# A change to a kernel

A Trainium2 kernel in raw Bass. Each change is traced through the code before it is run; then its result is given, and at the end why.

## The inputs

From the reference program:

~~~python
kernel_name = 'mk_adj_resnorm_d4_adj_r2_419e8f'
~~~

The reference program's inputs, by name, type and shape:

~~~text
x: float32 [64, 128, 256]
adj: float32 [64, 128, 128]
nodemask: bool [64, 128]
L0_gnn_W_qkv: float32 [256, 1536]
L0_gnn_W_out: float32 [512, 256]
L0_gnn_b_out: float32 [256]
L1_gnn_W1: float32 [512, 256]
L1_gnn_b1: float32 [512]
L1_gnn_gamma: float32 [512]
L1_gnn_beta: float32 [512]
L1_gnn_W2: float32 [256, 512]
L1_gnn_b2: float32 [256]
L2_gnn_Wv: float32 [256, 256]
L2_gnn_bv: float32 [256]
L2_gnn_aw: float32 [512, 1]
L2_gnn_ab: float32 [1]
L2_gnn_Wk: float32 [3, 256, 256]
L2_gnn_bk: float32 [3, 256]
L3_gnn_W: float32 [256, 512]
~~~

## The kernel

This version passes the check below. Parts that the changes do not touch are left out, as marked.

~~~python
from contextlib import ExitStack
import concourse.bass as bass
from concourse import mybir
F32 = mybir.dt.float32
F32R = mybir.dt.float32r
BF16 = mybir.dt.bfloat16
U8 = mybir.dt.uint8
ALU = mybir.AluOpType
ACT = mybir.ActivationFunctionType
AX_X = mybir.AxisListType.X
AX_XY = mybir.AxisListType.XY
P = 128
# ... lines 13 to 21 left out
def gnn_stack_kernel(nc, x, adj, nodemask, W_qkv, W_out, b_out, W1, b1, gamma, beta, W2, b2,
                     Wv, bv, aw, ab, Wk, bk, W3, out):
    NG, N, D = x.shape
    G = 2
    ITERS = NG // G
    DC = D // P
    INNER = HEADS * DH
# ... lines 29 to 31 left out
    QKB = 2 * INNER // P
    SCALE = float(DH) ** -0.5
    VX = DH + 1
    assert N == P and D == 256 and DHID == 512 and INNER == 512 and QKB == 8
    ctx = ExitStack()
    with ctx:
# ... lines 38 to 40 left out
        place = [arena_base]
        def at(name, shape, dt=F32, keep=True):
            size = 1
            for n in shape[1:]:
                size *= n
            size *= {F32: 4, F32R: 4, BF16: 2, U8: 1}[dt]
            t = nc.alloc_sbuf_tensor_at(name, shape, dt, offset=place[0])
            place[0] += (size + 31) // 32 * 32
            assert place[0] <= arena_base + free - 32, (name, place[0])
            return t
        def pair(name, shape):
            return at(name + "_hi", shape, F32R), at(name + "_lo", shape, F32R)
        ident = at("ident", [P, P])
        wqk = pair("wqk", [P, DC, 2, HEADS, DH])
        wvo = pair("wvo", [P, DC, INNER + D])
        wout = pair("wout", [P, IC, D])
        w1t = pair("w1t", [P, DC, DHID])
        w2t = pair("w2t", [P, HC, D])
        wk01 = pair("wk01", [P, DC, 2, D])
        wk2 = pair("wk2", [P, DC, D + 2])
        wi = pair("wi", [P, DC, P])
        w3t = pair("w3t", [P, DC, 2, D])
        bout_bc = at("bout_bc", [P, D])
        b1_bc = at("b1_bc", [P, DHID])
        b2_bc = at("b2_bc", [P, D])
        bk_bc = at("bk_bc", [P, D])
        bw_bc = at("bw_bc", [P, D])
        mask33 = at("mask33", [P, NG])
        gate_c = at("gate_c", [P, 1])
        mask_ab = at("mask_ab", [P, 4])
        mhalf = at("mhalf", [P, 1])
        eps_c = at("eps_c", [P, 1])
        vext = at("vext", [P, G, HEADS, VX])
        z2 = pair("z2", [P, G, D + 2])
        wone = at("wone", [P, G, 2])
        mrow_l = at("mrow_l", [P, G, P], BF16)
        mrow_r = at("mrow_r", [P, G, P], BF16)
        xin = at("xin", [P, G, D])
# ... lines 79 to 85 stand in the diff
        aT = pair("aT", [P, G, P])
        HT = at("HT", [P, G, P])
        BHT = at("BHT", [P, G, P])
        DHn = at("DHn", [P, G, P])
# ... lines 90 to 98 stand in the diff
        osb = at("osb", [P, HEADS, DH])
        oT = pair("oT", [P, G, IC, P])
        ys0 = at("ys0", [P, G, D])
        ysb = at("ysb", [P, G, D])
        x1 = at("x1", [P, G, D])
        x2 = at("x2", [P, G, D])
        x3 = at("x3", [P, G, D])
        xout = at("xout", [P, G, D])
        resid = at("resid", [P, G, D])
        x1_twice = at("x1_twice", [P, G, D])
        axT = pair("axT", [P, G, DC, P])
        hid = at("hid", [P, G, DHID])
        hT = pair("hT", [P, G, HC, P])
        z01 = at("z01", [P, G, 2, D])
        e1 = at("e1", [P, G, P])
        e2 = at("e2", [P, G, P])
        al = at("al", [P, G, P])
        alT = pair("alT", [P, G, P])
        yv = at("yv", [P, G, D])
        yT = pair("yT", [P, G, D])
        za = at("za", [P, G, D])
        zb = pair("zb", [P, G, D])
        m33 = at("m33", [P, G])
        cnt = at("cnt", [P, G])
        Be = at("Be", [P, G])
        degf = at("degf", [P, G])
        degb = at("degb", [P, G])
        dcol = at("dcol", [P, G, 2])
        dpos = at("dpos", [P, G])
        dsafe = at("dsafe", [P, G])
        drec = at("drec", [P, G])
        Dn = at("Dn", [P, G])
        rA = at("rA", [P, G])
        m8 = at("m8", [P, G, HEADS])
        rl = at("rl", [P, G, 2, HEADS // 2])
        sj = at("sj", [P, G, 2])
        den = at("den", [P, G])
        rden = at("rden", [P, G])
        NORM0, NORMH, NORM1, NORM2, NORM3 = range(5)
# ... lines 138 to 144 stand in the diff
        wout_raw = at("wout_raw", [P, IC, D])
        w1_raw = at("w1_raw", [P, HC, D])
        w2_raw = at("w2_raw", [P, DC, DHID])
        w3_raw = at("w3_raw", [P, DC, 2 * D])
        wk_raw = at("wk_raw", [P, 3, DC, D])
        wv2_raw = at("wv2_raw", [P, DC, D])
        aw_bc = at("aw_bc", [P, 2, D])
        bv_bc = at("bv_bc", [P, D])
        ab_bc = at("ab_bc", [P, 1])
        bk_raw = at("bk_raw", [P, 3, D])
        gamma_c = at("gamma_c", [P, HC])
        beta_c = at("beta_c", [P, HC])
        beta_bc = at("beta_bc", [P, HC, P])
        wvT = at("wvT", [P, IC, D])
        w2T_raw = at("w2T_raw", [P, HC, D])
        prod = at("prod", [P, 2, DC, D])
        wji = at("wji", [P, 2, DC])
        bprod = at("bprod", [P, 2, D])
# ... lines 163 to 169 stand in the diff
            return ctx.enter_context(nc.semaphore(name))
        ld_wqkv, ld_wout, ld_w1, ld_w2, ld_w3, ld_wk, ld_wv, ld_gate, ld_vec, ld_mask, ld_gb = (
            sem(n) for n in ("ld_wqkv", "ld_wout", "ld_w1", "ld_w2", "ld_w3", "ld_wk", "ld_wv", "ld_gate",
                             "ld_vec", "ld_mask", "ld_gb"))
        ident_ok = sem("ident_ok")
        pool_const = sem("pool_const")
        set_flat = sem("set_flat")
        set_maskf = sem("set_maskf")
        set_beta = sem("set_beta")
        set_prod = sem("set_prod")
        set_wji = sem("set_wji")
        set_pe = sem("set_pe")
# ... lines 182 to 187 stand in the diff
            sem("pe_" + n) for n in ("adjT", "xT0", "qk", "D", "v", "vo", "DHT", "AT", "S", "PT", "PV", "OT", "y0"))
        (act_adjT, act_xT0, act_gate, act_qk, act_v, act_vo, act_DHT, act_AT, act_exp, act_PT, act_OT,
         act_gT, act_adjTb, act_mrow, act_mbc) = (
            sem("act_" + n) for n in ("adjT", "xT0", "gate", "qk", "v", "vo", "DHT", "AT", "exp", "PT", "OT",
                                        "gT", "adjTb", "mrow", "mbc"))
        (dve_xT0, dve_HT, dve_wone, dve_m33, dve_Be, dve_Dn, dve_DH, dve_vo, dve_sub, dve_O, dve_OT, dve_y0, dve_mv0,
         dve_deg, dve_x1) = (sem("dve_" + n) for n in ("xT0", "HT", "wone", "m33", "Be", "Dn", "DH", "vo", "sub", "O", "OT", "y0",
                                                "mv0", "deg", "x1"))
        (pool_resid0, pool_BHT, pool_gate, pool_gT, pool_rs0) = (
            sem("pool_" + n) for n in ("resid0", "BHT", "gate", "gT", "rs0"))
        (pe_ax, pe_h, pe_hT, pe_y1, pe_xT2, pe_Z01, pe_Z2, pe_si, pe_T1, pe_T2, pe_xT3, pe_Z3, pe_T3) = (
            sem("pe_" + n) for n in ("ax", "h", "hT", "y1", "xT2", "Z01", "Z2", "si", "T1", "T2", "xT3", "Z3", "T3"))
        (act_ax, act_relu, act_hT, act_xT2, act_Z01, act_Z2, act_E, act_Y, act_xT3, act_za, act_zb,
         act_u, act_aT, act_x1, act_al) = (
            sem("act_" + n) for n in ("ax", "relu", "hT", "xT2", "Z01", "Z2", "E", "Y", "xT3", "za", "zb", "u",
                                        "aT", "x1", "al"))
        (dve_ax, dve_hb, dve_mvh, dve_hT, dve_mv1, dve_xT2, dve_Z2, dve_sj, dve_al, dve_Y, dve_Yl, dve_o2,
         dve_mv2, dve_xT3, dve_zb, dve_o3, dve_mv3, dve_hn, dve_x2, dve_x3,
         dve_alw) = (
            sem("dve_" + n) for n in ("ax", "hb", "mvh", "hT", "mv1", "xT2", "Z2", "sj", "al", "Y", "Yl", "o2",
                                      "mv2", "xT3", "zb", "o3", "mv3", "hn", "x2", "x3",
                                      "alw"))
        (pool_resid1, pool_rsh, pool_rs1, pool_rs2, pool_aT, pool_z0, pool_Yl, pool_out) = (
            sem("pool_" + n) for n in ("resid1", "rsh", "rs1", "rs2", "aT", "z0", "Yl", "out"))
        dve_fstep, dve_bstep, pool_fstep, pool_bstep = (
            sem(n) for n in ("dve_fstep", "dve_bstep", "pool_fstep", "pool_bstep"))
        DVE_FSTEPS, DVE_BSTEPS, POOL_FSTEPS, POOL_BSTEPS = 7 + 3 * G, 4 + 9 * G, 1 + G, 2 + 4 * G
        class Steps:
            def __init__(self, eng, counter, i, per_group):
                self.eng, self.counter, self.i, self.per_group, self.n = eng, counter, i, per_group, 0
# ... lines 218 to 221 left out
            def wait(self, n):
                self.eng.wait_ge(self.counter, self.i * self.per_group + n)
# ... lines 224 to 233 left out
        SET_WVT, SET_W2T, SET_W1, SET_W3, SET_WVO, SET_BW, SET_MASK = 1, 2, 3, 4, 5, 6, 7
        FIRST_FROM_PSUM = len(splits)
        for c in range(DC):
            splits.append((PS[:, 2 + c, :], w1t[0][:, c], w1t[1][:, c], None, (set_pe, SET_W1)))
        for c in range(DC):
            splits.append((PS[:, 4 + c, :].rearrange("p (t o) -> p t o", t=2), w3t[0][:, c], w3t[1][:, c], None,
                           (set_pe, SET_W3)))
        FIRST_FROM_SBUF = len(splits)
        splits.append((wout_raw[:], wout[0][:], wout[1][:], None, (ld_wout, 16)))
        for k in range(2):
            splits.append((wk_raw[:, k], wk01[0][:, :, k, :], wk01[1][:, :, k, :], None, (ld_wk, 48)))
        splits.append((wk_raw[:, 2], wk2[0][:, :, 0:D], wk2[1][:, :, 0:D], None, (ld_wk, 48)))
        FIRST_DERIVED = len(splits)
        splits.append((PS[:, bQ, :].rearrange("p (c d) -> p c d", c=DC), wvo[0][:, :, INNER:], wvo[1][:, :, INNER:],
                       None, (set_pe, SET_WVO)))
        for k in range(HC):
            splits.append((w2T_raw[:, k], w2t[0][:, k], w2t[1][:, k], gamma_c[:, k:k + 1], (set_copy, 2)))
        splits.append((wji[:, 0, :], wk2[0][:, :, D], wk2[1][:, :, D], None, (set_wji, 1)))
        for c in range(DC):
            splits.append((wji[:, 1, c:c + 1].to_broadcast([P, P]), wi[0][:, c, :], wi[1][:, c, :], None,
                           (set_wji, 1)))
        N_SPLITS = len(splits)
        N_COPIES = 4
        N_SMALL = 3
        xg = x.rearrange("g n d -> n g d")
        ag = adj.rearrange("g n m -> n g m")
        og = out.rearrange("g n d -> n g d")
# ... lines 261 to 267 stand in the diff
            eng.wait_ge(ld_vec, 16 * 3)
        dve_past, pool_past = sem("dve_past"), sem("pool_past")
        def settle(eng):
            eng.sem_inc(dve_past if eng is nc.vector else pool_past, 1)
        block = ctx.enter_context(nc.Block())
        @block.sync
        def _(sp):
            sp.dma_start(wqkv_raw[:].rearrange("p c h t d -> p c (h t d)"),
                         W_qkv.rearrange("(c p) n -> p c n", p=P)).then_inc(ld_wqkv, 16)
# ... lines 277 to 282 stand in the diff
            sp.dma_start(bk_raw[:], bk.partition_broadcast(P)).then_inc(ld_gate, 16)
# ... lines 284 to 294 stand in the diff
                sp.wait_ge(dve_deg, i + 1)
                sp.wait_ge(dve_DH, i * G + G)
                sp.wait_ge(pool_resid0, i + 1)
                sp.wait_ge(act_mbc, i + 1)
                sp.wait_ge(act_mrow, i * 2 + 2)
# ... lines 300 to 306 stand in the diff
                used(j + 1)
                load_group(j + 2)
                store_group(j)
            store_group(ITERS - 2)
            store_group(ITERS - 1)
            sp.wait_ge(y_out, 16 * ITERS)
        @block.tensor
        def _(pe):
            def mm3(dst, lhs, rhs, start=True, stop=True):
                pe.matmul(dst, lhs[0], rhs[0], start=start, stop=False)
                pe.matmul(dst, lhs[0], rhs[1], start=False, stop=False)
                return pe.matmul(dst, lhs[1], rhs[0], start=False, stop=stop)
            def both(t, *index):
                return t[0][index], t[1][index]
            A = slice(None)
            def set_up():
                pe.wait_ge(ident_ok, 2)
                pe.wait_ge(set_flat, 1)
                for k in range(IC):
                    for c in range(DC):
                        last = pe.transpose(PS[:, bA + k // 2, (k % 2) * D + c * P:(k % 2) * D + (c + 1) * P],
                                            wv_flat[:, c, k * P:(k + 1) * P], ident[:])
                last.then_inc(set_pe, 1)
                pe.wait_ge(ld_w2, 16)
                for k in range(HC):
                    for c in range(DC):
                        last = pe.transpose(PS[:, bQ + k // 2, (k % 2) * D + c * P:(k % 2) * D + (c + 1) * P],
                                            w2_raw[:, c, k * P:(k + 1) * P], ident[:])
                last.then_inc(set_pe, 1)
                pe.wait_ge(ld_w1, 16)
                for c in range(DC):
                    for k in range(HC):
                        last = pe.transpose(PS[:, 2 + c, k * P:(k + 1) * P], w1_raw[:, k, c * P:(c + 1) * P], ident[:])
                last.then_inc(set_pe, 1)
                pe.wait_ge(ld_w3, 16)
                for c in range(DC):
                    for t in range(2):
                        for o in range(DC):
                            last = pe.transpose(PS[:, 4 + c, t * D + o * P:t * D + (o + 1) * P],
# ... lines 346 to 351 stand in the diff
                        last = pe.matmul(PS[:, bQ, c * D:(c + 1) * D], wvT[:, k, c * P:(c + 1) * P], wout_raw[:, k, :],
                                         start=(k == 0), stop=(k == IC - 1))
                last.then_inc(set_pe, 1)
                pe.wait_ge(set_beta, 1)
                for k in range(HC):
                    last = pe.matmul(PS[:, bR, 0:D], beta_bc[:, k, :], w2T_raw[:, k, :],
# ... lines 358 to 364 stand in the diff
                    pe.wait_ge(dve_o2, j * G + 1)
                for g in range(G):
                    last = pe.transpose(PS[:, bA, g * P:(g + 1) * P], adj_in[:, g, :], ident[:])
                last.then_inc(pe_adjT, 1)
            def xT0_(i):
                pe.wait_ge(x_in, i * 16 + 16)
                pe.wait_ge(dve_O, i * G)
                for c in range(DC):
                    for g in range(G):
                        last = pe.transpose(PS[:, bE, (c * G + g) * P:(c * G + g + 1) * P],
                                            xin[:, g, c * P:(c + 1) * P], ident[:])
                last.then_inc(pe_xT0, 1)
            def qk_(i, k):
                bank = (bC, bD)[k % 2]
                if k == 0:
                    pe.wait_ge(act_xT0, i + 1)
                    pe.wait_ge(dve_xT0, i + 1)
# ... lines 382 to 386 left out
                for m in range(2 * k, 2 * k + 2):
                    t, h = m // 4, 2 * (m % 4)
                    for c in range(DC):
                        last = mm3(PS[:, bank, (m % 2) * G * P:(m % 2 + 1) * G * P],
                                   both(wqk, A, c, t, slice(h, h + 2)), both(xT0, A, c),
                                   start=(c == 0), stop=(c == DC - 1))
                last.then_inc(pe_qk, 1)
            def D_(i):
# ... lines 395 to 398 left out
                for g in range(G):
                    last = pe.matmul(PS[:, bA, 2 * g:2 * g + 2], HT[:, g, :], wone[:, g, :], start=True, stop=True)
                last.then_inc(pe_D, 1)
            def v_(i, g):
                bv_, bo_ = ((bB, bD), (bE, bC))[g]
                for c in range(DC):
                    last = mm3(PS[:, bv_, :], both(xT0, A, c, g), both(wvo, A, c, slice(0, INNER)),
# ... lines 406 to 408 left out
                for c in range(DC):
                    last = mm3(PS[:, bo_, 0:D], both(xT0, A, c, g), both(wvo, A, c, slice(INNER, INNER + D)),
                               start=(c == 0), stop=(c == DC - 1))
                last.then_inc(pe_vo, 1)
            def DHT_(i):
                pe.wait_ge(dve_DH, i * G + G)
                for g in range(G):
                    last = pe.transpose(PS[:, bA, g * P:(g + 1) * P], DHn[:, g, :], ident[:])
                last.then_inc(pe_DHT, 1)
            def AT_(i):
                pe.wait_ge(act_DHT, i + 1)
                pe.wait_ge(pool_BHT, i * G + G)
                for g in range(G):
                    last = pe.matmul(PS[:, bA, g * P:(g + 1) * P], BHT[:, g, :], DHT[:, g, :], start=True, stop=True)
                last.then_inc(pe_AT, 1)
            def S_(i, t):
# ... lines 425 to 429 left out
                banks = ((bB, bD), (bC, bE))[t]
# ... lines 431 to 435 left out
                for k in range(HEADS // 2):
                    for par in range(2):
                        p = par * DH
                        last = pe.matmul(PS[:, banks[par], k * P:(k + 1) * P], qk[p:p + DH, k, t, :],
                                         qk[p:p + DH, QKB // 2 + k, t, :], start=False,
                                         stop=(k == HEADS // 2 - 1), skip_group_check=True)
                last.then_inc(pe_S, 1)
            def PT_(i, t):
                pe.wait_ge(act_exp, i * G + t + 1)
                for h in range(HEADS):
                    last = pe.transpose(PS[:, (bB, bD)[h // 4], (h % 4) * P:(h % 4 + 1) * P], prob[:, t, h, :],
                                        ident[:])
# ... lines 448 to 458 left out
            def OT_(i, t, j):
# ... lines 460 to 462 left out
                for k in range(IC):
                    last = pe.transpose(PS[:, bP, k * P:(k + 1) * P], osb[:, 2 * k:2 * k + 2, :], ident[:])
                last.then_inc(pe_OT, 1)
            def W_(i, t):
# ... lines 467 to 470 left out
                dst = PS[:, (bB, bD)[t], 0:D]
# ... lines 472 to 474 left out
            def ax_(j, g, n):
# ... lines 476 to 479 left out
                for c in range(DC):
                    last = pe.matmul(PS[:, (bP, bA)[g], c * P:(c + 1) * P], x1[:, g, c * P:(c + 1) * P], AT[:, g, :],
# ... lines 482 to 505 left out
            def xT2_(j):
                pe.wait_ge(dve_x2, j * G + G)
                for c in range(DC):
                    for g in range(G):
                        last = pe.transpose(PS[:, bR, (c * G + g) * P:(c * G + g + 1) * P],
                                            x2[:, g, c * P:(c + 1) * P], ident[:])
                last.then_inc(pe_xT2, 1)
            def xT3_(j, g):
                pe.wait_ge(dve_x3, j * G + g + 1)
                for c in range(DC):
                    last = pe.transpose(PS[:, (bQ, bR)[g], c * P:(c + 1) * P], x3[:, g, c * P:(c + 1) * P], ident[:])
                last.then_inc(pe_xT3, 1)
            def Z_(j, g, i):
# ... lines 519 to 527 left out
                for c in range(DC):
                    last = mm3(PS[:, (bQ, bA)[g], 0:D + 2], both(xT2, A, c, g), both(wk2, A, c),
# ... lines 530 to 542 left out
            def T2_(j, g):
                pe.wait_ge(act_Y, j * G + g + 1)
                pe.wait_ge((dve_Yl, pool_Yl)[g], j + 1)
                mm3(PS[:, (bA, bQ)[g], 0:D], both(alT, A, g), both(yT, A, g)).then_inc(pe_T2, 1)
            def Z3_(j, g):
                pe.wait_ge(act_xT3, j * G + g + 1)
                pe.wait_ge(dve_xT3, j * G + g + 1)
                for c in range(DC):
                    last = mm3(PS[:, (bP, bA)[g], :], both(xT2, A, c, g), both(w3t, A, c),
# ... lines 552 to 559 left out
            def group(i, j, n):
# ... lines 561 to 613 left out
                    adjT_(n, j)
                if B:
                    xT3_(j, 0)
                    xT3_(j, 1)
                if L:
                    qk_(n, 0)
                if B:
                    Z3_(j, 0)
                    Z3_(j, 1)
                    T3_(j, 0)
                if F:
                    ax_(i, 0, n)
                if L:
                    qk_(n, 1)
                if B:
                    T3_(j, 1)
                if F:
# ... lines 631 to 637 stand in the diff
                group(j + 1, j, j + 2)
            group(ITERS - 1, ITERS - 2, None)
            group(None, ITERS - 1, None)
        @block.scalar
        def _(act):
            act.dma_start(mask8[:], nodemask).then_inc(ld_mask, 16)
            act.dma_start(beta_c[:], beta.rearrange("(k p) -> p k", p=P), allow_slow_non_contiguous=True).then_inc(ld_gb, 16)
            act.dma_start(gamma_c[:], gamma.rearrange("(k p) -> p k", p=P), allow_slow_non_contiguous=True).then_inc(ld_gb, 16)
            act.dma_start(wv2_raw[:], Wv.rearrange("(c p) n -> p c n", p=P)).then_inc(ld_wv, 16)
            copy = ACT.Copy
            def set_up():
                def move(dst, src, n):
                    act.wait_ge(set_pe, n)
                    act.activation(dst, src, copy).then_inc(set_copy, 1)
                for n, (src, hi, lo, factor, (ready, value)) in enumerate(splits):
# ... lines 653 to 658 stand in the diff
                    else:
# ... lines 660 to 666 stand in the diff
                act.activation(adjT[:].rearrange("p g n -> p (g n)"), PS[:, bA, 0:G * P], copy).then_inc(act_adjT, 1)
            def xT0_(i):
                act.wait_ge(pe_xT0, i + 1)
                act.activation(xT0[0][:].rearrange("p c g n -> p (c g n)"), PS[:, bE, :], copy).then_inc(act_xT0, 1)
            def gate_(i):
                act.wait_ge(act_adjT, i + 1)
                act.wait_ge(pool_gT, i)
                act.activation(gate[:], adjT[:], ACT.Exp, scale=-1.0).then_inc(act_gate, 1)
            def mask_(i):
                act.wait_ge(m_in, i * 16 + 16)
                act.wait_ge(pe_S, i * G)
                act.wait_ge(pool_gate, i)
                for dst, a in ((mrow_l, 0), (mrow_r, 2)):
                    act.activation(dst[:].rearrange("p g n -> p (g n)"), mask_bc8[:], ACT.Identity,
                                   bias=mask_ab[:, a + 1:a + 2], scale=mask_ab[:, a:a + 1]).then_inc(act_mrow, 1)
                act.activation(mbc[:], mask_bc8[:], copy).then_inc(act_mbc, 1)
            def gT_(i):
                act.wait_ge(pool_gate, i + 1)
                act.activation(gT[0][:], gate[:], copy).then_inc(act_gT, 1)
            def carry(i):
                act.wait_ge(dve_al, i * G)
                act.wait_ge(pool_aT, i)
                act.activation(adjTb[:], adjT[:], copy).then_inc(act_adjTb, 1)
            def qk_(i, k):
                act.wait_ge(pe_qk, i * 4 + k + 1)
                act.activation(qk[:, 2 * k:2 * k + 2].rearrange("p m g n -> p (m g n)"),
                               PS[:, (bC, bD)[k % 2], :], copy).then_inc(act_qk, 1)
            def v_(i, g):
                bv_, bo_ = ((bB, bD), (bE, bC))[g]
# ... lines 696 to 701 left out
            def DHT_(i):
                act.wait_ge(pe_DHT, i + 1)
                act.activation(DHT[:].rearrange("p g n -> p (g n)"), PS[:, bA, 0:G * P], copy).then_inc(act_DHT, 1)
            def AT_(i):
                act.wait_ge(pe_AT, i + 1)
                act.activation(AT[:].rearrange("p g n -> p (g n)"), PS[:, bA, 0:G * P], copy).then_inc(act_AT, 1)
# ... lines 708 to 710 left out
            def PT_(i, t):
                act.wait_ge(pe_PT, i * G + t + 1)
                act.activation(probT[:].rearrange("p (b k) n -> p b (k n)", b=2), PS[:, bB:bD + 1, :], copy)\
# ... lines 714 to 727 left out
            def ax_(j, g):
                act.wait_ge(pe_ax, j * G + g + 1)
                act.activation(axT[0][:, g].rearrange("p c n -> p (c n)"), PS[:, (bP, bA)[g], 0:D], copy)\
# ... lines 731 to 749 left out
            def Z2_(j, g):
                act.wait_ge(pe_Z2, j * G + g + 1)
                act.wait_ge(dve_sj, j * G + g + 1)
                act.activation(z2[0][:, g, 0:D], PS[:, (bQ, bA)[g], 0:D], copy).then_inc(act_Z2, 1)
            def E_(j, g):
                act.wait_ge(pe_si, j + 1)
                act.wait_ge(dve_sj, j * G + g + 1)
                src = PS[:, bP, g * P:(g + 1) * P]
                act.activation(e1[:, g], src, ACT.Exp, bias=sj[:, g, 0:1]).then_inc(act_E, 1)
                act.activation(e2[:, g], src, ACT.Exp, bias=sj[:, g, 1:2], scale=SLOPE).then_inc(act_E, 1)
# ... lines 760 to 765 left out
            def Z3_(j, g):
                act.wait_ge(pe_Z3, j * G + g + 1)
                act.activation(zb[0][:, g], PS[:, (bP, bA)[g], D:2 * D], copy).then_inc(act_zb, 1)
                act.activation(za[:, g], PS[:, (bP, bA)[g], 0:D], copy).then_inc(act_za, 1)
            def group(i, j, n):
# ... lines 771 to 823 left out
                    xT0_(n)
                    adjT_(n)
                if B:
                    xT3_(j, 0)
                    xT3_(j, 1)
                if L:
                    qk_(n, 0)
                if B:
                    Z3_(j, 0)
                    Z3_(j, 1)
                if F:
                    x1_(i, 0)
                    ax_(i, 0)
                if L:
                    qk_(n, 1)
                if F:
                    ax_(i, 1)
# ... lines 841 to 847 stand in the diff
                group(j + 1, j, j + 2)
            group(ITERS - 1, ITERS - 2, None)
            group(None, ITERS - 1, None)
        @block.vector
        def _(dve):
            def f32(t):
                return t.bitcast(F32)
            def set_up():
                dve.wait_ge(ld_wqkv, 16)
                dve.tensor_copy(wv_flat[:].rearrange("p c (h d) -> p c h d", h=HEADS), wqkv_raw[:, :, :, 2, :])\
                    .then_inc(set_flat, 1)
                def rows():
                    dve.wait_ge(ld_mask, 16)
                    dve.tensor_scalar(maskf[:], mask8[:], MIX, None, ALU.mult).then_inc(set_maskf, 1)
                    dve.wait_ge(ld_gb, 32)
                    dve.tensor_copy(beta_bc[:], beta_c[:].unsqueeze(2).to_broadcast([P, HC, P])).then_inc(set_beta, 1)
                def gate_vectors():
                    dve.wait_ge(set_prod, 2)
                    dve.tensor_reduce(wji[:], prod[:], AX_X, ALU.add).then_inc(set_wji, 1)
                    dve.wait_ge(set_prod, 3)
                    dve.tensor_reduce(bsum[:], bprod[:], AX_XY, ALU.add).then_inc(set_small, 1)
                    dve.wait_ge(set_small, 1)
                    dve.tensor_tensor(gate_c[:], bsum[:], ab_bc[:], ALU.add).then_inc(set_small, 1)
                    dve.tensor_reduce(bk_bc[:], bk_raw[:].rearrange("p k d -> p d k"), AX_X, ALU.add).then_inc(set_small, 1)
                for n, (src, hi, lo, factor, (ready, value)) in enumerate(splits):
# ... lines 873 to 878 stand in the diff
                    dve.wait_ge(set_hi, n + 1)
                    dve.wait_ge(ready, value)
                    if factor is None:
                        dve.tensor_tensor(lo, src, f32(hi), ALU.subtract).then_inc(set_lo, 1)
                    else:
                        dve.scalar_tensor_tensor(lo, src, factor, f32(hi), ALU.mult, ALU.subtract).then_inc(set_lo, 1)
            def low_part(lo, src, hi, hi_ready, value, done):
                dve.wait_ge(hi_ready, value)
                dve.tensor_tensor(lo, src, f32(hi), ALU.subtract).then_inc(done, 1)
            def stats(step, src, n, g, done):
                aggregate(step, step.count(dve.bn_stats(st[:, n, g], src)), n, g, done)
            def aggregate(step, counted, n, g, done):
                step.wait(counted)
                settle(dve)
                dve.bn_aggr(mv[:, n, g], st[:, n, g]).then_inc(done, 1)
            def normalise(dst, src, n, g, scale_ready, value, done):
                dve.wait_ge(scale_ready, value)
                dve.tensor_scalar(dst, src, mv[:, n, g, 0:1], rs[:, n, g, 1:2], ALU.subtract, ALU.mult)\
                    .then_inc(done, 1)
            def front(i):
                step = Steps(dve, dve_fstep, i, DVE_FSTEPS)
                counted = {}
                def xT0_():
                    low_part(xT0[1][:].rearrange("p c g n -> p (c g n)"), PS[:, bE, :],
                             xT0[0][:].rearrange("p c g n -> p (c g n)"), act_xT0, i + 1, dve_xT0)
                def incidence():
                    dve.wait_ge(act_adjT, i + 1)
                    dve.tensor_scalar(HT[:], adjT[:], 0.0, None, ALU.not_equal).then_inc(dve_HT, 1)
                    dve.tensor_copy(wone[:, :, 0:1], adjT[:, :, 0:1]).then_inc(dve_wone, 1)
                    dve.tensor_copy(m33[:], mask33[:, bass.ds(i * G, G)]).then_inc(dve_m33, 1)
                def counts():
# ... lines 910 to 913 left out
                    dve.wait_ge(a_in, i * 16 + 16)
                    dve.tensor_reduce(degf[:], adj_in[:], AX_X, ALU.add).then_inc(dve_deg, 1)
                def Dn_():
                    dve.wait_ge(pe_D, i + 1)
                    step.done(dve.tensor_copy(dcol[:].rearrange("p g t -> p (g t)"), PS[:, bA, 0:2 * G]))
# ... lines 919 to 925 left out
                    for g in range(G):
                        dve.tensor_scalar(DHn[:, g], adj_in[:, g], 0.0, Dn[:, g:g + 1], ALU.not_equal, ALU.mult)\
                            .then_inc(dve_DH, 1)
                def vo_(g):
                    dve.wait_ge(act_vo, i * G + g + 1)
                    dve.scalar_tensor_tensor(vo[1][:, g], PS[:, (bD, bC)[g], 0:D], m33[:, g:g + 1], f32(vo[0][:, g]),
                                             ALU.mult, ALU.subtract).then_inc(dve_vo, 1)
                def scores(t):
                    dve.wait_ge(pe_S, i * G + t + 1)
                    return (PS[:, bB:bD + 1, :], PS[:, bC:bE + 1, :])[t].rearrange("p b (h n) -> p b h n", n=P)
# ... lines 936 to 938 left out
                def sub_(t):
                    s = scores(t)
                    m = m8[:, t].rearrange("p (b h) -> p b h", b=2).unsqueeze(3).to_broadcast([P, 2, HEADS // 2, P])
                    dve.tensor_tensor(prob[:, t].rearrange("p (b h) n -> p b h n", b=2), s, m, ALU.subtract)\
# ... lines 943 to 957 left out
                def y0_(t):
                    dve.wait_ge(pe_y0, i * G + t + 1)
                    dve.wait_ge(pool_resid0, i + 1)
                    dve.tensor_tensor(ys0[:, t], PS[:, (bB, bD)[t], 0:D], ys0[:, t], ALU.add).then_inc(dve_y0, 1)
# ... lines 962 to 969 left out
            def back(j):
                step = Steps(dve, dve_bstep, j, DVE_BSTEPS)
                counted = {}
                def ax_(g):
                    low_part(axT[1][:, g].rearrange("p c n -> p (c n)"), PS[:, (bP, bA)[g], 0:D],
# ... lines 975 to 1000 left out
                def Z_(g):
                    s = PS[:, (bQ, bA)[g], D:D + 1]
# ... lines 1003 to 1005 left out
                def z2_(g):
                    low_part(z2[1][:, g, 0:D], PS[:, (bQ, bA)[g], 0:D], z2[0][:, g, 0:D], act_Z2, j * G + g + 1,
# ... lines 1008 to 1015 left out
                def all_(g):
                    dve.wait_ge(act_al, j * G + g + 1)
                    dve.wait_ge(dve_alw, j * G + g + 1)
                    dve.tensor_tensor(alT[1][:, g], al[:, g], f32(alT[0][:, g]), ALU.subtract).then_inc(dve_al, 1)
# ... lines 1020 to 1031 left out
                def o2_(g):
                    dve.wait_ge(pe_T2, j * G + g + 1)
                    dve.wait_ge(pool_z0, j * G + g + 1)
                    dve.scalar_tensor_tensor(ysb[:, g], PS[:, (bA, bQ)[g], 0:D], rden[:, g:g + 1], z01[:, g, 0],
# ... lines 1036 to 1050 left out
                def zb_(g):
                    dve.wait_ge(act_za, j * G + g + 1)
                    low_part(zb[1][:, g], PS[:, (bP, bA)[g], D:2 * D], zb[0][:, g], act_zb, j * G + g + 1, dve_zb)
# ... lines 1054 to 1062 left out
            def group(i, j, n):
# ... lines 1064 to 1160 left out
                    mv0_(1)
                if B:
                    zb_(0)
                if F:
                    x1_(1)
                if B:
                    zb_(1)
                    o3_(0)
                if F:
                    back(i)[1](0)
                    back(i)[1](1)
                if B:
                    o3_(1)
                if F:
                    assert fstep.n == DVE_FSTEPS, fstep.n
                if B:
# ... lines 1177 to 1183 stand in the diff
                group(j + 1, j, j + 2)
            group(ITERS - 1, ITERS - 2, None)
            group(None, ITERS - 1, None)
        @block.gpsimd
        def _(pool):
            def set_up():
                pool.memset(ident[:], 0.0).then_inc(ident_ok, 1)
                pool.wait_ge(ident_ok, 1)
                pool.affine_select(out=ident[:], in_=ident[:], compare_op=ALU.not_equal, fill=1.0, base=0,
                                   pattern=[[-1, P]], channel_multiplier=1).then_inc(ident_ok, 1)
                pool.dma_start(bout_bc[:], b_out.partition_broadcast(P)).then_inc(ld_vec, 16)
                pool.dma_start(b1_bc[:], b1.partition_broadcast(P)).then_inc(ld_vec, 16)
                pool.dma_start(b2_bc[:], b2.partition_broadcast(P)).then_inc(ld_vec, 16)
                pool.memset(vext[:, :, :, DH:VX], 1.0 / MIX).then_inc(pool_const, 1)
                pool.memset(z2[0][:, :, D:D + 2].bitcast(F32), 1.0).then_inc(pool_const, 1)
                pool.memset(z2[1][:, :, D:D + 2].bitcast(F32), 0.0).then_inc(pool_const, 1)
                pool.memset(wone[:, :, 1:2], 1.0).then_inc(pool_const, 1)
# ... lines 1201 to 1209 left out
                        last = pool.memset(mask_ab[base:base + rows, col:col + 1], second)
                    last.then_inc(pool_const, 1)
                pool.wait_ge(pool_const, 11)
                for base in (0, DH):
                    for col, first in enumerate((BIG, -BIG, 0.0, 1.0)):
                        last = pool.memset(mask_ab[base:base + 1, col:col + 1], first)
                    last.then_inc(pool_const, 1)
                pool.wait_ge(pool_const, 13)
                pool.wait_ge(ld_wv, 16)
                pool.wait_ge(ld_gate, 16 * 4)
                for t in range(2):
                    pool.tensor_tensor(prod[:, t], wv2_raw[:], aw_bc[:, t:t + 1, :].to_broadcast([P, DC, D]), ALU.mult)\
                        .then_inc(set_prod, 1)
                pool.tensor_tensor(bprod[:], aw_bc[:], bv_bc[:].unsqueeze(1).to_broadcast([P, 2, D]), ALU.mult)\
                    .then_inc(set_prod, 1)
                for n, (src, hi, lo, factor, (ready, value)) in enumerate(splits):
# ... lines 1226 to 1232 stand in the diff
                step.done(pool.tensor_tensor(rs[:, n, gs, 0], mv[:, n, gs, 1], eps_c[:].to_broadcast([P, graphs]),
                                             ALU.add))
                return pool.tensor_tensor(rs[:, n, gs, 1], rs[:, n, gs, 0], mhalf[:].to_broadcast([P, graphs]),
                                          ALU.pow)
            def front(i):
                step = Steps(pool, pool_fstep, i, POOL_FSTEPS)
                def operator():
                    pool.wait_ge(dve_Be, i + 1)
                    settle(pool)
                    for g in range(G):
                        pool.tensor_scalar(BHT[:, g], HT[:, g], Be[:, g:g + 1], None, ALU.mult)\
                            .then_inc(pool_BHT, 1)
                def resid_():
                    pool.wait_ge(x_in, i * 16 + 16)
                    pool.tensor_tensor(ys0[:], xin[:], bout_bc[:].unsqueeze(1).to_broadcast([P, G, D]), ALU.add)\
                        .then_inc(pool_resid0, 1)
                def gate_():
# ... lines 1250 to 1252 left out
                    step.done(pool.tensor_tensor(gate[:], gate[:], adjT[:], ALU.add))
                    pool.tensor_tensor(flat, flat, mbc[:], ALU.mult).then_inc(pool_gate, 1)
                def gT_():
                    pool.wait_ge(act_gT, i + 1)
                    pool.tensor_tensor(gT[1][:], gate[:], gT[0][:].bitcast(F32), ALU.subtract).then_inc(pool_gT, 1)
# ... lines 1258 to 1260 left out
            def back(j):
# ... lines 1262 to 1273 left out
                def out_(g):
# ... lines 1275 to 1278 left out
                    pool.tensor_scalar(xout[:, g], ysb[:, g], mv[:, NORM3, g, 0:1], rs[:, NORM3, g, 1:2],
                                       ALU.subtract, ALU.mult).then_inc(pool_out, 1)
                def aT_():
                    pool.wait_ge(act_aT, j + 1)
                    pool.tensor_tensor(aT[1][:], adjTb[:], aT[0][:].bitcast(F32), ALU.subtract).then_inc(pool_aT, 1)
# ... lines 1284 to 1286 left out
                def Yl_():
                    pool.wait_ge(act_Y, j * G + 2)
                    pool.tensor_tensor(yT[1][:, 1], yv[:, 1], yT[0][:, 1].bitcast(F32), ALU.subtract)\
                        .then_inc(pool_Yl, 1)
                return step, resid_, rsh_, rs1_, rs2_, out_, aT_, z0_, Yl_
            def group(i, j, n):
                F, B = i is not None, j is not None
                if F:
                    fstep, operator, fresid_, gate_, gT_, rs0_ = front(i)
                if B:
                    bstep, resid_, rsh_, rs1_, rs2_, out_, aT_, z0_, Yl_ = back(j)
                if B:
                    rsh_(0)
                    rsh_(1)
                    resid_(0)
                    resid_(1)
                if F:
                    operator()
                    gate_()
                if B:
                    rs1_()
                if F:
                    gT_()
                    fresid_()
                if B:
                    aT_()
                    z0_(0)
                    z0_(1)
                    Yl_()
                    rs2_()
                if F:
                    rs0_(0)
                    rs0_(1)
                if B:
                    out_(0)
                    out_(1)
                if F:
                    assert fstep.n == POOL_FSTEPS, fstep.n
                if B:
# ... lines 1326 to 1332 stand in the diff
                group(j + 1, j, j + 2)
            group(ITERS - 1, ITERS - 2, None)
            group(None, ITERS - 1, None)
_INS = ['x', 'adj', 'nodemask', 'L0_gnn_W_qkv', 'L0_gnn_W_out', 'L0_gnn_b_out', 'L1_gnn_W1', 'L1_gnn_b1',
        'L1_gnn_gamma', 'L1_gnn_beta', 'L1_gnn_W2', 'L1_gnn_b2', 'L2_gnn_Wv', 'L2_gnn_bv', 'L2_gnn_aw', 'L2_gnn_ab',
        'L2_gnn_Wk', 'L2_gnn_bk', 'L3_gnn_W']
def kernel(**inputs):
    import numpy as _np
    import concourse.bacc as _bacc
    from concourse import mybir as _mybir
    from concourse.bass_utils import run_bass_kernel_spmd as _run
    nc = _bacc.Bacc("TRN2", target_bir_lowering=False, num_devices=1)
    arrays, args = {}, []
    for name in _INS:
        a = _np.ascontiguousarray(inputs[name])
        if a.dtype == _np.bool_:
            a = a.view(_np.uint8)
# ... lines 1350 to 1356 left out
~~~

## The check

Each version is built for the chip and then run in the instruction-level simulator with its race detector on. The run must end, and the outputs must be finite and agree with the reference within bounds. A version can fail by a data race, a semaphore race, a deadlock, NaN or inf, wrong values, a read of memory that it has not written, or a refusal by the build. The simulator fills memory that was never written with NaN and refuses most reads of bytes that still belong to an earlier tile.

## Change 1, to the kernel above

~~~diff
--- before.py
+++ after.py
@@ -79,7 +79,6 @@
         adj_in = at("adj_in", [P, G, P])
         mask_bc8 = at("mask_bc8", [P, G * P], U8)
         work_base = place[0]
-        adjT = at("adjT", [P, G, P])
         adjTb = at("adjTb", [P, G, P])
         gate = at("gate", [P, G, P])
         gT = pair("gT", [P, G, P])
@@ -90,9 +89,7 @@
         DHT = at("DHT", [P, G, P])
         AT = at("AT", [P, G, P])
         mbc = at("mbc", [P, G * P])
-        xT0 = pair("xT0", [P, DC, G, P])
         xT2 = pair("xT2", [P, DC, G, P])
-        qk = at("qk", [P, QKB, G, P])
         vo = pair("vo", [P, G, D])
         prob = at("prob", [P, 2, HEADS, P])
         probT = at("probT", [P, HEADS, P])
@@ -138,7 +135,10 @@
         st = at("st", [P, 5, G, 6])
         mv = at("mv", [P, 5, G, 2])
         rs = at("rs", [P, 5, G, 2])
-        work_end = place[0]
+        early_base = place[0]
+        adjT = at("adjT", [P, G, P])
+        xT0 = pair("xT0", [P, DC, G, P])
+        qk = at("qk", [P, QKB, G, P])
         place[0] = work_base
         wqkv_raw = at("wqkv_raw", [P, DC, HEADS, 3, DH])
         wv_flat = at("wv_flat", [P, DC, INNER])
@@ -163,7 +163,7 @@
         bsum = at("bsum", [P, 1])
         mask8 = at("mask8", [NG, P], U8)
         maskf = at("maskf", [NG, P])
-        assert place[0] <= work_end
+        assert place[0] <= early_base
         PS = ctx.enter_context(nc.psum_tensor("PS", [P, 8, 512], F32))
         bA, bB, bD, bC, bE, bP, bQ, bR = range(8)
         def sem(name):
@@ -182,6 +182,7 @@
         set_copy = sem("set_copy")
         set_hi = sem("set_hi")
         set_lo = sem("set_lo")
+        set_pool_lo = sem("set_pool_lo")
         set_small = sem("set_small")
         x_in, a_in, m_in, y_out = (sem(n) for n in ("x_in", "a_in", "m_in", "y_out"))
         (pe_adjT, pe_xT0, pe_qk, pe_D, pe_v, pe_vo, pe_DHT, pe_AT, pe_S, pe_PT, pe_PV, pe_OT, pe_y0) = (
@@ -261,7 +262,8 @@
         mask_rows = nodemask.rearrange("(i g) n -> i (g n)", g=G)
         def set_up_done(eng):
             eng.wait_ge(set_hi, N_SPLITS)
-            eng.wait_ge(set_lo, N_SPLITS)
+            eng.wait_ge(set_lo, N_SPLITS - (FIRST_DERIVED - FIRST_FROM_SBUF))
+            eng.wait_ge(set_pool_lo, FIRST_DERIVED - FIRST_FROM_SBUF)
             eng.wait_ge(set_copy, N_COPIES)
             eng.wait_ge(set_small, N_SMALL)
             eng.wait_ge(pool_const, 13)
@@ -277,6 +279,12 @@
             sp.dma_start(w2_raw[:], W2.rearrange("(c p) n -> p c n", p=P)).then_inc(ld_w2, 16)
             sp.dma_start(w1_raw[:], W1.rearrange("(c p) n -> p c n", p=P)).then_inc(ld_w1, 16)
             sp.dma_start(w3_raw[:], W3.rearrange("(c p) n -> p c n", p=P)).then_inc(ld_w3, 16)
+            def load_group(i):
+                sp.dma_start(adj_in[:], ag[:, bass.ds(i * G, G), :]).then_inc(a_in, 16)
+                sp.dma_start(xin[:], xg[:, bass.ds(i * G, G), :]).then_inc(x_in, 16)
+                sp.dma_start(mask_bc8[:], mask_rows[bass.ds(i, 1), :].rearrange("a n -> (a n)").partition_broadcast(P))\
+                    .then_inc(m_in, 16)
+            load_group(0)
             sp.dma_start(aw_bc[:], aw.rearrange("(t n) a -> t (n a)", t=2).partition_broadcast(P)).then_inc(ld_gate, 16)
             sp.dma_start(bv_bc[:], bv.partition_broadcast(P)).then_inc(ld_gate, 16)
             sp.dma_start(ab_bc[:], ab.partition_broadcast(P)).then_inc(ld_gate, 16)
@@ -284,11 +292,6 @@
             sp.dma_start(wout_raw[:], W_out.rearrange("(c p) n -> p c n", p=P)).then_inc(ld_wout, 16)
             for k in range(3):
                 sp.dma_start(wk_raw[:, k], Wk[k].rearrange("(c p) n -> p c n", p=P)).then_inc(ld_wk, 16)
-            def load_group(i):
-                sp.dma_start(adj_in[:], ag[:, bass.ds(i * G, G), :]).then_inc(a_in, 16)
-                sp.dma_start(xin[:], xg[:, bass.ds(i * G, G), :]).then_inc(x_in, 16)
-                sp.dma_start(mask_bc8[:], mask_rows[bass.ds(i, 1), :].rearrange("a n -> (a n)").partition_broadcast(P))\
-                    .then_inc(m_in, 16)
             def used(i):
                 sp.wait_ge(pe_adjT, i + 1)
                 sp.wait_ge(pe_xT0, i + 1)
@@ -300,7 +303,6 @@
             def store_group(j):
                 sp.wait_ge(pool_out, j * G + G)
                 sp.dma_start(og[:, bass.ds(j * G, G), :], xout[:]).then_inc(y_out, 16)
-            load_group(0)
             used(0)
             load_group(1)
             with sp.Fori(0, ITERS - 2) as j:
@@ -346,6 +348,9 @@
                                                 w3_raw[:, o, t * D + c * P:t * D + (c + 1) * P], ident[:])
                 last.then_inc(set_pe, 1)
                 pe.wait_ge(set_copy, 2)
+                pe.wait_ge(set_hi, FIRST_FROM_SBUF)
+                pe.wait_ge(set_lo, FIRST_FROM_SBUF)
+                group(None, None, 0)
                 pe.wait_ge(ld_wout, 16)
                 for c in range(DC):
                     for k in range(IC):
@@ -358,7 +363,7 @@
                                      start=(k == 0), stop=(k == HC - 1))
                 last.then_inc(set_pe, 1)
                 pe.wait_ge(set_maskf, 1)
-                pe.transpose(PS[:, bA, 0:NG], maskf[:], ident[0:NG, 0:NG]).then_inc(set_pe, 1)
+                pe.transpose(PS[:, bB, 0:NG], maskf[:], ident[0:NG, 0:NG]).then_inc(set_pe, 1)
             def adjT_(i, j):
                 pe.wait_ge(a_in, i * 16 + 16)
                 if j is not None:
@@ -631,7 +636,6 @@
                     ax_(i, 1, n)
             set_up()
             set_up_done(pe)
-            group(None, None, 0)
             group(0, None, 1)
             group(1, 0, 2)
             with pe.Fori(1, ITERS - 2) as j:
@@ -653,6 +657,8 @@
                     if n == FIRST_FROM_PSUM:
                         move(wvT[:].rearrange("p (b k) d -> p b (k d)", b=2), PS[:, bA:bA + 2, :], SET_WVT)
                         move(w2T_raw[:].rearrange("p (b k) d -> p b (k d)", b=2), PS[:, bQ:bQ + 2, :], SET_W2T)
+                    if n == FIRST_FROM_SBUF:
+                        group(None, None, 0)
                     act.wait_ge(ready, value)
                     if factor is None:
                         act.activation(hi, src, copy).then_inc(set_hi, 1)
@@ -660,7 +666,7 @@
                         act.wait_ge(ld_gb, 32)
                         act.activation(hi, src, copy, scale=factor).then_inc(set_hi, 1)
                 move(bw_bc[:], PS[:, bR, 0:D], SET_BW)
-                move(mask33[:], PS[:, bA, 0:NG], SET_MASK)
+                move(mask33[:], PS[:, bB, 0:NG], SET_MASK)
             def adjT_(i):
                 act.wait_ge(pe_adjT, i + 1)
                 act.wait_ge(act_adjTb, i)
@@ -841,7 +847,6 @@
                     x1_(i, 1)
             set_up()
             set_up_done(act)
-            group(None, None, 0)
             group(0, None, 1)
             group(1, 0, 2)
             with act.Fori(1, ITERS - 2) as j:
@@ -873,6 +878,7 @@
                     if n == FIRST_FROM_PSUM:
                         rows()
                     if n == FIRST_DERIVED:
+                        group(None, None, 0)
                         gate_vectors()
                     if FIRST_FROM_SBUF <= n < FIRST_DERIVED:
                         continue
@@ -1177,7 +1183,6 @@
                     assert bstep.n == DVE_BSTEPS, bstep.n
             set_up()
             set_up_done(dve)
-            group(None, None, 0)
             group(0, None, 1)
             group(1, 0, 2)
             with dve.Fori(1, ITERS - 2) as j:
@@ -1226,7 +1231,7 @@
                     if FIRST_FROM_SBUF <= n < FIRST_DERIVED:
                         pool.wait_ge(set_hi, n + 1)
                         pool.wait_ge(ready, value)
-                        pool.tensor_tensor(lo, src, hi.bitcast(F32), ALU.subtract).then_inc(set_lo, 1)
+                        pool.tensor_tensor(lo, src, hi.bitcast(F32), ALU.subtract).then_inc(set_pool_lo, 1)
             def scale(step, n, g, ready, value, graphs=1):
                 pool.wait_ge(ready, value)
                 gs = slice(g, g + graphs)
@@ -1326,7 +1331,6 @@
                     assert bstep.n == POOL_BSTEPS, bstep.n
             set_up()
             set_up_done(pool)
-            group(None, None, 0)
             group(0, None, 1)
             group(1, 0, 2)
             with pool.Fori(1, ITERS - 2) as j:
~~~

### Trace

1. Hunks in order.
- `adjT`, `xT0` and `qk` leave their places after `work_base` and are allocated after `rs`, from `early_base`. The set-up overlay still starts at `work_base`.
- `assert place[0] <= early_base` replaces the bound `work_end`.
- New semaphore `set_pool_lo`. `set_up_done` waits `set_lo` up to `N_SPLITS` minus the Pool share, and `set_pool_lo` up to that share.
- SP: `load_group` is defined and called for 0 before the `ld_gate` loads.
- PE: two waits and `group(None, None, 0)` enter `set_up` after `set_copy` 2. The mask transpose goes to `bB`. The old call goes.
- ACT: the group runs at `n == FIRST_FROM_SBUF`; the last move reads `bB`.
- DVE: the group runs at `n == FIRST_DERIVED`, before `gate_vectors()`.
- Pool: low parts increment `set_pool_lo`; its group call goes.

2. Does the overlay fit below `early_base`? Set-up bytes per partition: `wqkv_raw` 12288, five 4096 buffers (`wv_flat`, `wout_raw`, `w1_raw`, `w2_raw`, `w3_raw`), `wk_raw` 6144, `wv2_raw` and `aw_bc` 4096, `bv_bc` 1024, `bk_raw` 3072, `beta_bc` 2048, `wvT`, `w2T_raw` and `prod` 12288, `bprod` 2048, small ones about 800. That is about 64 KiB (64288). The working buffers up to `hT` alone give: 12288 for the graph matrices and `mbc`, `xT2` and `vo` 8192, `prob` and `probT` 12288, `osb` and `oT` 10240, eight 2048 buffers 16384, `axT`, `hid`, `hT` 16384, which is 75776. The assert holds with room. The three moved tensors keep their sizes, so the arena total is unchanged.

3. Do the early writes touch set-up bytes? The printed lookahead parts write `adjT` (`adjT_`), both parts of `xT0`, and `qk` (`qk_` for k 0 and 1). All start at `early_base` or above, and no set-up tensor reaches there. The loads write `adj_in`, `mask_bc8` (placed before `work_base`) and `xin` (placed earlier still). No overlay conflict on the printed lines. Whether the omitted part of the DVE `group` puts anything besides `xT0_` under the lookahead is not visible; `incidence` sits in `front`, and its result `HT` lies 6144 to 7168 bytes into the overlay, inside `wqkv_raw`. Those lines are left out, so nothing is concluded from them.

4. PSUM before the early group. Bank numbers: bA 0, bB 1, bD 2, bC 3, bE 4, bP 5, bQ 6, bR 7. Set-up has W_v transposes in 0 and 1, W2 in 6 and 7, W1 in 2 and 3, W3 in 4 and 5. The group writes 0 (`adjT_`), 4 (`xT0_`), then 3 and 2 (`qk_` k 0, 1). Bank 0 was read by the move with `SET_WVT`, and PE has waited `set_copy` 2. Banks 2 to 5 are read by the W1 and W3 splits: high on ACT, low on DVE.
 The last of those splits is number `FIRST_FROM_SBUF - 1`, so both finish by `set_hi` and `set_lo` equal to `FIRST_FROM_SBUF`. PE waits both. The PSUM page of the Trainium skill says two engines on one bank and quadrant raise a collision; here the reads have completed.

5. Is `set_lo >= FIRST_FROM_SBUF` unambiguous? Under the old scheme a Pool low part could have supplied one of those counts. Now Pool increments only `set_pool_lo`: `wout`, two `wk01`, `wk2`, four in all, equal to `FIRST_DERIVED - FIRST_FROM_SBUF`. DVE does `continue` on exactly those four, so `set_lo` ends at `N_SPLITS - 4` and has one incrementing engine. `set_up_done` names both totals. Meeting the wait means the first DVE low parts, and no others, have ended.

6. Are the operands of `qk_` ready? It reads `wqk` high and low and `xT0`. The weight's split entries stand in omitted lines; `FIRST_FROM_PSUM = len(splits)` comes after them, and the later printed entries have none for `wqk`, so its entries have indices below `FIRST_FROM_PSUM`. The two PE waits cover them. For `xT0`, `act_xT0` 1 and `dve_xT0` 1 are waited. The DVE low part itself waits `act_xT0` 1, so ACT and DVE do not read bank 4 together.

7. Can the four queues wait on each other for ever? PE posts `set_pe` 1 to 4, then waits for copies and splits that need only these and early loads. DVE runs `rows()` on `ld_mask` and `ld_gb`, which ACT issues first. After its split `FIRST_FROM_SBUF - 1`, DVE skips four entries and enters its group, with no need of ACT's later high parts.
 ACT enters its group after its own split `FIRST_FROM_SBUF - 1` and waits `pe_xT0`, `pe_adjT`, `pe_qk`. PE waits in return for `act_xT0` and `dve_xT0`, both reachable. Printed previous-group thresholds, `dve_O` at `i * G` and `act_adjTb` at `i`, are zero. Lines 382 to 386 inside `qk_` are left out. After the group, PE goes to `ld_wout`, posts `SET_WVO`, and the rest proceeds. Pool needs `set_hi` above `FIRST_FROM_SBUF`, which ACT posts after the group; DVE's `gate_vectors` needs `set_prod`, which Pool posts before that. No cycle appears.

8. SP order: `load_group(0)` has no wait in front, and its three semaphores are its own. `used(0)` and `load_group(1)` still follow the set-up loads, and `used(0)` requires `pe_adjT`, `pe_xT0` and the other readers before `adj_in`, `xin` and `mask_bc8` are overwritten.

9. Mask transpose in bank 1. Its previous reader was the W_v move, complete at `set_copy` 2. The matching `move(mask33[:], PS[:, bB, 0:NG], SET_MASK)` reads the same columns after `set_pe` 7. The next write to `bB` comes after `set_up_done(pe)`, which waits `set_copy` 4, and that move is the fourth copy. In bank 0 the mask would have met ACT's unawaited read of `adjT`; the new bank avoids that. Banks 6 and 7 for `wvo` and `bw` are untouched by the early group.

10. Set-up bytes before working buffers overwrite them. With the prologue removed, the first working writes follow `set_up_done` directly. Pool's reads of `wout_raw` and `wk_raw` end by `set_pool_lo` 4; `prod` and `wji` end through `set_small` and `set_lo`; PE's reads of `beta_bc`, `w2T_raw` and `maskf` end through copies 3 and 4. Each reader has a count.

11. Names and removed calls. `set_up` calls `group` only when run, at the end of each engine function, where `group` is already defined. Pool's `group` has only F and B branches, so dropping its call removes no instruction. `group(0, None, 1)` then finds `pe_qk` and `act_qk` at 2, the same values as before.

12. Forecast: no fault met on the printed lines. The riskiest new access is the early PE write into banks 2 to 5 while splits read them, closed by `pe.wait_ge(set_lo, FIRST_FROM_SBUF)` with its `set_hi` partner, made exact by `set_pool_lo`. Remaining doubt is the omitted lookahead lines on DVE. A pass is expected.

Verdict before the run: it passes the check (chance of passing: 88 in 100).

### Result

The version passed the check.

## Why change 1 passed

A near version failed with a semaphore race:

~~~text
SemaphoreRace: Pool (I-3546) increments semaphore 121:set_lo from 8 to 9 and is not ordered after PE (I-302)'s wait for it >= 8, which can be met by DVE (I-2436) (incremented it to 1), DVE (I-2439) (incremented it to 2), DVE (I-2442) (incremented it to 3), DVE (I-2445) (incremented it to 4), DVE (I-2452) (incremented it to 5), DVE (I-2455) (incremented it to 6), DVE (I-2458) (incremented it to 7), DVE (I-2461) (incremented it to 8) and also by DVE (I-2436) (incremented it to 1), DVE (I-2439) (incremented it to 2), DVE (I-2442) (incremented it to 3), DVE (I-2445) (incremented it to 4), DVE (I-2452) (incremented it to 5), DVE (I-2455) (incremented it to 6), DVE (I-2458) (incremented it to 7) a [cut]
~~~

From that version to this one:

~~~diff
--- before.py
+++ after.py
@@ -183,4 +183,5 @@
         set_hi = sem("set_hi")
         set_lo = sem("set_lo")
+        set_pool_lo = sem("set_pool_lo")
         set_small = sem("set_small")
         x_in, a_in, m_in, y_out = (sem(n) for n in ("x_in", "a_in", "m_in", "y_out"))
@@ -262,5 +263,6 @@
         def set_up_done(eng):
             eng.wait_ge(set_hi, N_SPLITS)
-            eng.wait_ge(set_lo, N_SPLITS)
+            eng.wait_ge(set_lo, N_SPLITS - (FIRST_DERIVED - FIRST_FROM_SBUF))
+            eng.wait_ge(set_pool_lo, FIRST_DERIVED - FIRST_FROM_SBUF)
             eng.wait_ge(set_copy, N_COPIES)
             eng.wait_ge(set_small, N_SMALL)
@@ -656,5 +658,5 @@
                         move(wvT[:].rearrange("p (b k) d -> p b (k d)", b=2), PS[:, bA:bA + 2, :], SET_WVT)
                         move(w2T_raw[:].rearrange("p (b k) d -> p b (k d)", b=2), PS[:, bQ:bQ + 2, :], SET_W2T)
-                    if n == FIRST_DERIVED:
+                    if n == FIRST_FROM_SBUF:
                         group(None, None, 0)
                     act.wait_ge(ready, value)
@@ -877,6 +879,6 @@
                         rows()
                     if n == FIRST_DERIVED:
+                        group(None, None, 0)
                         gate_vectors()
-                        group(None, None, 0)
                     if FIRST_FROM_SBUF <= n < FIRST_DERIVED:
                         continue
@@ -1230,5 +1232,5 @@
                         pool.wait_ge(set_hi, n + 1)
                         pool.wait_ge(ready, value)
-                        pool.tensor_tensor(lo, src, hi.bitcast(F32), ALU.subtract).then_inc(set_lo, 1)
+                        pool.tensor_tensor(lo, src, hi.bitcast(F32), ALU.subtract).then_inc(set_pool_lo, 1)
             def scale(step, n, g, ready, value, graphs=1):
                 pool.wait_ge(ready, value)
~~~

The weakest place is the early prologue on PE. It writes `bE`, `bC` and `bD` while the W1 and W3 low-part reads of PSUM may still run. The guard is `pe.wait_ge(set_lo, FIRST_FROM_SBUF)`, which is sound only if the eight increments that meet it are DVE's.

The near version's run shows the risk. PE (I-302) waits for `set_lo` >= 8. DVE takes it to 8, but Pool (I-3546) also increments it, and nothing orders that after the wait. There ACT entered its group only at `FIRST_DERIVED`, so it posted the high parts of the SBUF splits first and Pool could start. A Pool count could then stand in for an unfinished DVE read.

Two edits remove this. Pool now does `.then_inc(set_pool_lo, 1)`, so `set_lo` has one incrementing engine, and `set_up_done` waits on both totals. ACT's `group(None, None, 0)` at `FIRST_FROM_SBUF` also puts the high parts that Pool needs behind `pe_xT0`, which PE posts after the wait. Either edit alone was not run.

The deciding rule comes from the message: an increment that a `>=` wait did not count, but that could stand in for one it counted, must be ordered after that wait or after the increments that the wait counted.

On a chip. No chip run of this version is shown, and a pass in the simulator leaves that open.

The trace in hindsight. The forecast was right. Step 5 decided it: one incrementing engine on `set_lo`, with four Pool splits counted apart, is the difference that the near version's message names. Step 7 noted that Pool needs ACT's later high parts, but did not draw the second ordering from it.

One detail is false: step 12 puts the early PE write in banks 2 to 5, but the printed parts write banks 0, 4, 3 and 2, as step 4 says, and not bank 5.

The sums 64288 and 75776 recount correctly. Step 3 left the DVE lookahead open and step 7 left the omitted lines inside `qk_` open; the pass settles both for the simulator. Step 6 inferred the place of the `wqk` splits from left-out lines; the near run's wait for 8, with four PSUM splits, agrees with four earlier entries. Step 9's "unawaited read" also rests on lines left out of `qk_`.

To carry over. When work is moved behind a partial wait on a counter that several engines increment, check that only the intended increments can reach the threshold. A full-total wait that was sound says nothing about a partial one on the same semaphore.
